# A change to a kernel

A Trainium2 kernel in raw Bass. Each change is traced through the code before it is run; then its result is given, and at the end why.

## The inputs

From the reference program:

~~~python
kernel_name = 'mk_gnn_resnorm_d2_gnn_r32_3bb84b'
~~~

The reference program's inputs, by name, type and shape:

~~~text
x: float32 [256, 768]
src: int32 [4096]
dst: int32 [4096]
L0_gnn_W1: float32 [768, 6144]
L0_gnn_a_src1: float32 [8, 768]
L0_gnn_a_dst1: float32 [8, 768]
L0_gnn_b1: float32 [6144]
L0_gnn_W2: float32 [6144, 768]
L0_gnn_a_src2: float32 [1, 768]
L0_gnn_a_dst2: float32 [1, 768]
L0_gnn_b2: float32 [768]
L1_gnn_W1: float32 [768, 1024]
L1_gnn_a_src1: float32 [4, 256]
L1_gnn_a_dst1: float32 [4, 256]
L1_gnn_b1: float32 [1024]
L1_gnn_g1: float32 [1024]
L1_gnn_be1: float32 [1024]
L1_gnn_Wr1: float32 [768, 1024]
L1_gnn_br1: float32 [1024]
L1_gnn_W2: float32 [1024, 768]
L1_gnn_a_src2: float32 [1, 768]
L1_gnn_a_dst2: float32 [1, 768]
L1_gnn_b2: float32 [768]
L1_gnn_g2: float32 [768]
L1_gnn_be2: float32 [768]
L1_gnn_Wr2: float32 [1024, 768]
L1_gnn_br2: float32 [768]
~~~

## The kernel

This version passes the check below. Parts that the changes do not touch are left out, as marked.

~~~python
from contextlib import ExitStack
import concourse.bass as bass
from concourse import mybir
ALU = mybir.AluOpType
ACT = mybir.ActivationFunctionType
F32 = mybir.dt.float32
F32R = mybir.dt.float32r
BF16 = mybir.dt.bfloat16
I32 = mybir.dt.int32
P = 128
N = 256
NT = N // P
D = 768
KD = D // P
H0 = 8
H1, C1 = 4, 256
HC = H1 * C1
KH = HC // P
E = 4096
ET = E // P
BANK = 512
SLOPE = 0.2
EPS = 1e-5
FAR = -1.0e30
CH = KD
# ... lines 26 to 30 left out
A_CONV2, A_GAT1A, A_GAT1B, A_GAT2 = H0, H0 + 1, H0 + 2, H0 + 3
HH = H1 // 2
HW = HH * C1
def block1_plan():
# ... lines 35 to 39 left out
    def group(what, part, k, width, who, slots, used):
# ... lines 41 to 45 left out
        for m, (slot, need) in enumerate(zip(slots, used)):
# ... lines 47 to 50 left out
            plan.append(dict(what=what, part=part, k=k + m, width=width, raw_group=g, raw_at=m * width,
                             first=m == 0, chunks=len(slots), free=free, full=16 * loads[g],
# ... lines 53 to 68 left out
    for i in range(0, 2 * KH, 2):
        slots, needs = [], []
        for j in (i, i + 1):
            slot = (j + 4) % CH
            slots.append(slot)
            if j < CH:
                lo, hi = D * slot // HW, (D * (slot + 1) - 1) // HW
# ... lines 76 to 81 left out
def build_gnn(nc, x, src, dst, b0_W1, b0_as1, b0_ad1, b0_b1, b0_W2, b0_as2, b0_ad2, b0_b2,
# ... lines 83 to 87 left out
    with ctx:
        def sb(name, shape, dt=F32):
            return ctx.enter_context(nc.sbuf_tensor(name, shape, dt))
        def sem(name):
            return ctx.enter_context(nc.semaphore(name))
        x_sb = sb("x_sb", [P, NT, D])
        xT_hi = sb("xT_hi", [P, KD, N], F32R)
        xT_lo = sb("xT_lo", [P, KD, N], F32R)
        counts = sb("counts", [P, NT, N])
        far = sb("far", [P, NT, N])
# ... lines 98 to 106 left out
        hs = sb("hs", [P, NT * HC])
        h_hi = sb("h_hi", [P, NT * HC], F32R)
        h_lo = sb("h_lo", [P, NT * HC], F32R)
# ... lines 110 to 112 left out
        zT_lo = sb("zT_lo", [P, KH, N], F32R)
        z = sb("z", [P, KH * N])
# ... lines 115 to 121 stand in the diff
        PAIRS = NT * H1
        a_s = sb("a_s", [P, PAIRS])
        a_d = sb("a_d", [P, PAIRS])
        a_d2 = sb("a_d2", [P, PAIRS])
# ... lines 126 to 131 stand in the diff
        rz = sb("rz", [P, PAIRS])
        stats = sb("stats", [P, NT, 2, 6])
# ... lines 134 to 148 left out
        ps = ctx.enter_context(nc.psum_tensor("ps", [P, 8 * BANK], F32))
        PROJ, ACC = 0, 3 * BANK
        S_AT, T_AT = 6 * BANK, 7 * BANK
        NAT_AT = [0, 6 * BANK]
        X1T_AT = [3 * BANK, 5 * BANK]
# ... lines 154 to 159 stand in the diff
        chunk_used = sem("chunk_used")
        first_loaded = sem("first_loaded")
# ... lines 162 to 166 left out
        att_loaded = sem("att_loaded")
# ... lines 168 to 179 left out
        far_done = sem("far_done")
        b1_ps = sem("b1_ps")
# ... lines 182 to 187 stand in the diff
        a_dst_done = sem("a_dst_done")
        scores_bc = sem("scores_bc")
        masked = sem("masked")
        top_done = sem("top_done")
        m_done = sem("m_done")
        bias_done = sem("bias_done")
        exps_done = sem("exps_done")
        emax_done = sem("emax_done")
        p_done = sem("p_done")
        rz_done = sem("rz_done")
        norm_done = sem("norm_done")
# ... lines 199 to 201 left out
        wt_ps = sem("wt_ps")
        wt_hi_done = sem("wt_hi_done")
# ... lines 204 to 210 stand in the diff
        nat_done = sem("nat_done")
        biased = sem("biased")
# ... lines 213 to 243 left out
        def slot_hi(c):
            return ring_hi[:, c * D:(c + 1) * D]
        def slot_lo(c):
            return ring_lo[:, c * D:(c + 1) * D]
        def raw_chunk(c):
            return raw[:, c // 2, (c % 2) * D:(c % 2 + 1) * D]
        def split_hi(eng, p, c, reused=True):
            if p is FIRST_PHASE and c == 0:
                eng.wait_ge(first_loaded, 16)
            elif c % 2 == 0 or p is FIRST_PHASE and c == 1:
                eng.wait_ge(raw_full[c // 2], 16 * p + 16)
            if reused:
                eng.wait_ge(chunk_used, CH * p + c - CH + 1)
            eng.activation(slot_hi(c), raw_chunk(c), ACT.Copy).then_inc(hi_done, 1)
# ... lines 258 to 263 left out
        def split_lo(eng, p, c):
            eng.wait_ge(hi_done, CH * p + c + 1)
            eng.tensor_tensor(slot_lo(c), raw_chunk(c), slot_hi(c).bitcast(F32), ALU.subtract)\
               .then_inc(lo_count(p, c)[0], 1)
        def split_hi1(eng, q):
            if q["first"]:
                eng.wait_ge(raw_full[q["raw_group"]], q["full"])
            eng.wait_ge(chunk_used, q["used"])
# ... lines 272 to 284 left out
        def heads_of(a):
            return HH if is_gat1(a) else 1
        def first_head(a):
            return HH * (a - A_GAT1A) if is_gat1(a) else 0
        def feat(t, a, i):
            if is_gat1(a):
                at = i * HC + (a - A_GAT1A) * HW
                return t[:, at:at + HW]
            return t[:, i * D:(i + 1) * D]
# ... lines 294 to 297 left out
        def source_at(a, i):
            if is_gat1(a):
                at = i * HC + (a - A_GAT1A) * HW
                return ps[:, at:at + HW]
            at = (ACC if isinstance(a, int) and a in (0, A_CONV2) else PROJ) + i * D
            return ps[:, at:at + D]
        def pT_at(a, k):
            return (2 - 2 * k + a - A_GAT1A) * BANK if is_gat1(a) else T_AT
# ... lines 306 to 318 stand in the diff
            return (t[:, k0:k1, i * P:(i + 1) * P],
                    ps[:, at:at + (k1 - k0) * P].rearrange("p (k n) -> p k n", n=P))
        def shift(i):
            at = NT * N + i * D
            return am[:].rearrange("p a b c -> p (a b c)")[:, at:at + D]
# ... lines 324 to 331 left out
        def scaled_late(a):
            return isinstance(a, int) and a >= A_CONV2
# ... lines 334 to 398 left out
        def _(pool):
# ... lines 400 to 408 left out
            def features_lo(a, tiles=range(NT)):
                for i in tiles:
                    pool.wait_ge(h_hi_done, 2 * a + i + 1)
                    pool.tensor_tensor(feat(h_lo, a, i), summed(a, i), feat(h_hi, a, i).bitcast(F32),
                                       ALU.subtract).then_inc(h_lo_done, 1)
            def phase_lo(p):
                for c in range(POOL_CH):
# ... lines 416 to 425 stand in the diff
                pool.tensor_tensor(x_sb[:, i, :], x_sb[:, i, :], rows_d[:, 3, :], ALU.add).then_inc(xb_done, 1)
            with pool.Fori(1, H0) as h:
# ... lines 428 to 463 left out
            pool.wait_ge(rows_loaded, 16 * 8)
            pool.tensor_tensor(rows_d[:, 2, :], rows_d[:, 2, :], rows_d[:, 3, :], ALU.add).then_inc(be_added, 1)
# ... lines 466 to 472 stand in the diff
                split_lo1(pool, q)
            features_lo(A_GAT2, tiles=(0,))
            for q in narrow[8:10]:
                split_lo1(pool, q)
            features_lo(A_GAT2, tiles=(1,))
# ... lines 478 to 483 left out
            pool.tensor_tensor(y1, y1, rows_d[:, 1, :], ALU.mult).then_inc(scaled, 1)
# ... lines 485 to 487 left out
        def _(act):
            def load_att(n, a_src, a_dst, width, reused=True):
                if reused:
                    act.wait_ge(a_dst_done, 2 * n)
                for half_at, v in ((0, a_src), (1, a_dst)):
                    act.dma_start(att[:, half_at * width:(half_at + 1) * width], v.partition_broadcast(P))\
                       .then_inc(att_loaded, 16)
# ... lines 495 to 502 left out
            for b in range(3):
                act.wait_ge(xT_ps, b + 1)
                act.activation(xT_hi[:, 2 * b:2 * b + 2, :].rearrange("p k n -> p (k n)"),
                               ps[:, (5 + b) * BANK:(6 + b) * BANK], ACT.Copy).then_inc(xT_hi_done, 1)
# ... lines 507 to 511 left out
            def features_copy(a, chunks, tile0=None, tiles=range(NT)):
                for i in tiles:
                    if i == 0 and tile0 is not None:
                        act.wait_ge(tile0_done, tile0)
# ... lines 516 to 527 stand in the diff
                act.activation(to, t, ACT.Identity, bias=offset[:, i:i + 1], scale=rstd[:, i:i + 1])\
                   .then_inc(act_normed, 1)
            y = [z[:, i * D:(i + 1) * D] for i in range(NT)]
            def exps(a):
                act.wait_ge(bias_done, 2 * a + 2)
                for k in range(first_head(a), first_head(a) + heads_of(a)):
                    for i in range(NT):
                        c = 2 * k + i
                        act.activation(e1[:, k, i, :], am[:, k, i, :], ACT.Exp, bias=bias1[:, c:c + 1])\
# ... lines 537 to 542 stand in the diff
                    at = pT_at(a, k)
                    act.activation(pT_hi[:, first_head(a) + k, :, :].rearrange("p j n -> p (j n)"),
                                   ps[:, at:at + 2 * N], ACT.Copy).then_inc(pT_hi_done, 1)
            def weights_tiles_hi(a):
# ... lines 547 to 611 stand in the diff
            head(H0 - 1, last=True)
            act.wait_ge(xb_done, NT)
            act.dma_start(rows_d[:, 3, :], b1_br2.partition_broadcast(P)).then_inc(rows_loaded, 16)
            def chunks_hi(first, end):
                for q in plan[first:end]:
# ... lines 617 to 627 left out
            for i in range(NT):
                for part in range(2):
                    act.wait_ge(x1T_ps, 2 * i + part + 1)
                    act.activation(*x1T_part(xT_hi, i, part), ACT.Copy).then_inc(x1T_hi_done, 1)
# ... lines 632 to 644 left out
            act.wait_ge(a_dst_done, before(A_GAT2))
            for half_at, v in ((0, b1_as2), (1, b1_ad2)):
                act.dma_start(att[:, half_at * D:(half_at + 1) * D], v[0:1, :].partition_broadcast(P))\
                   .then_inc(att_loaded, 16)
# ... lines 649 to 652 left out
            def h1_hi(half_at, i):
                act.wait_ge(h1T_ps, NT * half_at + i + 1)
                act.activation(*h1T_part(zT_hi, half_at, i), ACT.Copy).then_inc(h1T_hi_done, 1)
# ... lines 656 to 674 left out
        def _(pe):
            def pieces(i):
                return ((0, BANK, 0), (BANK, D, BANK)) if i == 0 else ((0, N, D), (N, D, 2 * BANK))
            def product(at, i, lhs_hi, lhs_lo, w_hi, w_lo, start, stop, bank2_wait=None, piece=None):
                last = None
                for n, (a, b) in enumerate(three(lhs_hi, lhs_lo, w_hi, w_lo)):
                    for lo, hi, to in pieces(i) if piece is None else pieces(i)[piece:piece + 1]:
                        if to == 2 * BANK and n == 0 and bank2_wait is not None:
                            pe.wait_ge(*bank2_wait)
                        last = pe.matmul(ps[:, at + to:at + to + hi - lo], a, b[:, lo:hi],
                                         start=start and n == 0 and to != D,
                                         stop=stop and n == PASSES - 1, skip_group_check=True)
                return last
            def chunk(p, c):
                pe.wait_ge(*lo_count(p, c))
            def node_tile(t, k, i):
                return t[:, k, i * P:(i + 1) * P]
            def keep_warm(times, at):
                for _ in range(times):
                    pe.matmul(ps[:, at:at + BANK], zeros[:, 0:P], zeros[:, :], start=True, stop=True)
# ... lines 695 to 703 stand in the diff
                    pe.wait_ge(z_lo_done, 3 * h + c // 2 + 1)
                chunk(p, c)
                for i in range(NT):
                    last = product(ACC, i, node_tile(zT_hi, c, i), node_tile(zT_lo, c, i),
                                   slot_hi(c), slot_lo(c), False, False)
                last.then_inc(chunk_used, 1)
            def scores(a):
                pe.wait_ge(a_src_done, before(a) + 2 * heads_of(a))
# ... lines 712 to 715 left out
                last.then_inc(scores_bc, 1)
            def weights(a):
                for k in range(heads_of(a)):
                    if scaled_late(a):
                        pe.wait_ge(p_done, before(a) + 2 * (k + 1))
                    else:
                        pe.wait_ge(norm_done, before(a) + 2 * (k + 1))
# ... lines 723 to 729 left out
            def weights_tiles(a):
                for i in range(NT):
                    pe.wait_ge(p_done, before(a) + i + 1)
                    for j in range(NT):
                        last = pe.transpose(ps[:, WT_AT[i] + j * P:WT_AT[i] + (j + 1) * P],
# ... lines 735 to 745 stand in the diff
                        for j in range(NT):
                            f = [feat(t, 0, j)[:, ch:ch + P] for t in (h_hi, h_lo)]
                            for n, (a, b) in enumerate(three(*f, pT_hi[:, 0, j, :], pT_lo[:, 0, j, :])):
                                last = pe.matmul(ps[:, at:at + N], a, b,
                                                 start=c == 0 and j == 0 and n == 0,
# ... lines 751 to 757 stand in the diff
                        w = [t[:, 0, j, i * P:(i + 1) * P] for t in (pT_hi, pT_lo)]
                        for n, (l, r) in enumerate(three(*w, feat(h_hi, a, j), feat(h_lo, a, j))):
                            for lo, hi in ((0, BANK), (BANK, D)):
                                last = pe.matmul(ps[:, NAT_AT[i] + lo:NAT_AT[i] + hi], l, r[:, lo:hi],
# ... lines 762 to 780 left out
            def count_edges():
                for i in range(NT):
                    for t in range(ET):
                        if i == 0 and t % per_home == 0:
                            pe.wait_ge(hot_done, 2 * (t + per_home))
                        last = pe.matmul(ps[:, (6 + i) * BANK:(6 + i) * BANK + N], hot(t, 1)[:, i * P:(i + 1) * P],
                                         hot(t, 0), start=t == 0, stop=t == ET - 1)
# ... lines 788 to 794 stand in the diff
                    pe.wait_ge(counts_copied, 2)
# ... lines 796 to 810 stand in the diff
                    accumulate(2 * h, h - 1, c)
                aggregate_T(h)
            rest_of_head(1)
            with pe.Fori(2, H0) as h:
# ... lines 815 to 820 left out
            for c in range(CH):
                if c % 2 == 0:
                    pe.wait_ge(z_lo_done, 3 * (H0 - 1) + c // 2 + 1)
                chunk(PHASES - 1, c)
                last = last_accumulate(c, 0)
# ... lines 826 to 835 stand in the diff
            keep_warm(15, idle)
            weights_tiles(A_CONV2)
            keep_warm(3, idle)
            aggregate(A_CONV2)
# ... lines 840 to 853 left out
            def wide_product(q, at, tiles=range(NT)):
# ... lines 855 to 862 left out
                if NT - 1 in tiles:
                    last.then_inc(chunk_used, 1)
# ... lines 865 to 872 left out
            for i in range(NT):
                for q in w1a:
# ... lines 875 to 878 left out
                    wide_product(q, 0, tiles=(i,))
            for q in w1b:
                if q["k"] == 1:
# ... lines 882 to 888 stand in the diff
                        for j in range(NT):
                            f = [feat(t, a, j)[:, k * C1:(k + 1) * C1] for t in (h_hi, h_lo)]
                            w = [t[:, first_head(a) + k, j, i * P:(i + 1) * P] for t in (pT_hi, pT_lo)]
                            for n, (l, r) in enumerate(three(*w, *f)):
# ... lines 893 to 902 left out
            def transpose_h1(half_at, i):
                pe.wait_ge(h1_done, NT * half_at + i + 1)
# ... lines 905 to 926 left out
            for q in w2[:H1_PART]:
                if q["k"] == 2:
                    transpose_h1(1, 0)
                narrow_product(q, 0, 1).then_inc(chunk_used, 1)
# ... lines 931 to 934 left out
                last = narrow_product(q, 0, 0)
            last.then_inc(tile0_done, 1)
# ... lines 937 to 943 stand in the diff
                if q["k"] == 1:
                    scores(A_GAT2)
# ... lines 946 to 949 left out
                last.then_inc(chunk_used, 1)
# ... lines 951 to 958 left out
            for q in wr2[H1_PART:]:
                narrow_product(q, 3 * BANK, 1, piece=0).then_inc(chunk_used, 1)
        @block.vector
        def _(dve):
            def input_lo(b):
                dve.wait_ge(xT_hi_done, b + 1)
                dve.tensor_tensor(xT_lo[:, 2 * b:2 * b + 2, :].rearrange("p k n -> p (k n)"),
                                  ps[:, (5 + b) * BANK:(6 + b) * BANK],
                                  xT_hi[:, 2 * b:2 * b + 2, :].rearrange("p k n -> p (k n)").bitcast(F32),
                                  ALU.subtract).then_inc(xT_lo_done, 1)
# ... lines 969 to 972 left out
            input_lo(1)
            input_lo(2)
# ... lines 975 to 981 stand in the diff
                    dve.tensor_scalar(hot(t, which), iota[:, :], edges_f[:, which, t:t + 1], None,
                                      ALU.is_equal).then_inc(hot_done, 1)
                if t == per_home - 1:
                    for c in range(POOL_CH, CH):
                        split_lo(dve, FIRST_PHASE, c)
            def dots(a, t, half_at, done, tiles=range(NT)):
                n = heads_of(a)
# ... lines 989 to 1002 stand in the diff
                   .then_inc(b2_added, 1)
            def both_dots(a, between=()):
                pairs = a + 1 if not isinstance(a, int) or a < A_GAT1B else a
                dve.wait_ge(att_loaded, 32 * pairs)
# ... lines 1007 to 1013 stand in the diff
                        for q in between if i == 0 else ():
                            split_lo1(dve, q)
                else:
                    dots(a, a_s, 0, a_src_done)
                    dots(a, a_d, 1, a_dst_done)
            def maxima(a):
                upto = before(a) + 2 * heads_of(a)
                first = first_head(a)
                small = slice(2 * first, 2 * (first + heads_of(a)))
                dve.wait_ge(a_dst_done, upto)
                dve.wait_ge(scores_bc, a + 1)
                dve.tensor_scalar(a_d2[:, small], a_d[:, small], SLOPE, None, ALU.mult)
                for k in range(heads_of(a)):
                    for i in range(NT):
                        c = 2 * (first + k) + i
                        dve.tensor_tensor_reduce(am[:, first + k, i, :], ps[:, s_at(a, k):s_at(a, k) + N],
                                                 far[:, i, :], 1.0, -3.0e38, ALU.add, ALU.max, mx[:, c:c + 1])\
# ... lines 1031 to 1048 stand in the diff
                        greater(g, k, i)
                    for i in range(NT):
# ... lines 1051 to 1066 stand in the diff
                dve.reciprocal(rz[:, small], zsum[:, small]).then_inc(rz_done, 1)
            def weights_lo(a):
                for k in range(heads_of(a)):
# ... lines 1070 to 1072 left out
                    dve.tensor_tensor(pT_lo[:, g, :, :].rearrange("p j n -> p (j n)"), ps[:, at:at + 2 * N],
                                      pT_hi[:, g, :, :].rearrange("p j n -> p (j n)").bitcast(F32),
                                      ALU.subtract).then_inc(pT_lo_done, 1)
            def weights_tiles_lo(a):
                for i in range(NT):
                    dve.wait_ge(wt_hi_done, tiles_before(a) + i + 1)
                    to, transposed = weights_tile(pT_lo, i)
                    dve.tensor_tensor(to, transposed, weights_tile(pT_hi, i)[0].bitcast(F32), ALU.subtract)\
# ... lines 1081 to 1104 stand in the diff
            both_dots(0)
            for i in range(NT):
                dve.wait_ge(counted, i + 1)
                dve.tensor_copy(counts[:, i, :], ps[:, (6 + i) * BANK:(6 + i) * BANK + N]).then_inc(counts_copied, 1)
            dve.wait_ge(counts_copied, NT)
            for i in range(NT):
                loops = counts[:, i, i * P:(i + 1) * P]
                dve.tensor_tensor(loops, loops, ident[:, :], ALU.add).then_inc(counts_done, 1)
# ... lines 1113 to 1138 stand in the diff
            def layer_mean(n, i, parts):
                dve.wait_ge(stats_done, parts)
# ... lines 1141 to 1148 left out
                else:
                    dve.tensor_scalar(ve[:, i:i + 1], mv[:, i, 1:2], EPS, None, ALU.add).then_inc(ve_done, 1)
# ... lines 1151 to 1163 left out
            dve.wait_ge(rz_done, A_CONV2 + 1)
# ... lines 1165 to 1169 left out
            for i in range(NT):
                dve.wait_ge(nat_done, i + 1)
                dve.scalar_tensor_tensor(y[i], ps[:, NAT_AT[i]:NAT_AT[i] + D], rz[:, i:i + 1], x_sb[:, i, :],
                                         ALU.mult, ALU.add).then_inc(biased, 1)
# ... lines 1174 to 1183 left out
            x1_lo(1, 1)
            def columns(half_at):
# ... lines 1186 to 1192 stand in the diff
                                      rows_hc[:, 3, columns(half_at)], ALU.add).then_inc(r_added, 1)
            both_dots(A_GAT1A, between=mine[3:6])
            maxima(A_GAT1A)
            normalise(A_GAT1A)
# ... lines 1197 to 1204 left out
            def biased_half(half_at, i):
                a = A_GAT1A + half_at
                dve.wait_ge(nat_done, 2 * NT + i + 1 - NT * (1 - half_at))
                for k in range(first_head(a), first_head(a) + HH):
                    dve.scalar_tensor_tensor(y1[i][:, k * C1:(k + 1) * C1],
                                             ps[:, i * HC + k * C1:i * HC + (k + 1) * C1],
                                             rz[:, 2 * k + i:2 * k + i + 1], rows_hc[:, 0, k * C1:(k + 1) * C1],
                                             ALU.mult, ALU.add).then_inc(biased, 1)
                dve.wait_ge(biased, NT + HH * (NT * half_at + i + 1))
                dve.bn_stats(stats[:, i, half_at, :], y1[i][:, columns(half_at)]).then_inc(stats_done, 1)
            dve.wait_ge(rz_done, A_GAT1A + 1)
# ... lines 1216 to 1219 left out
            dve.wait_ge(rz_done, A_GAT1B + 1)
            def h1_half(half_at, i):
                cols, n = columns(half_at), NT * half_at + i + 1
                t = y1[i][:, cols]
                dve.scalar_tensor_tensor(t, t, mv[:, i, 0:1], rows_hc[:, 1, cols],
                                         ALU.subtract, ALU.mult).then_inc(norm1, 1)
                dve.wait_ge(norm1, n)
                dve.wait_ge(rstd_done, NT + i + 1)
                dve.scalar_tensor_tensor(t, t, rstd[:, i:i + 1], rows_hc[:, 2, cols],
                                         ALU.mult, ALU.add).then_inc(norm2, 1)
                dve.wait_ge(norm2, n)
                dve.wait_ge(r_added, NT * half_at + i + 1)
                at = i * HC + half_at * HW
                dve.scalar_tensor_tensor(t, t, 0.0, hs[:, at:at + HW], ALU.max, ALU.add).then_inc(h1_done, 1)
            def h1_lo(half_at, i):
                dve.wait_ge(h1T_hi_done, NT * half_at + i + 1)
# ... lines 1236 to 1259 left out
            dve.wait_ge(rz_done, A_GAT2 + 1)
            dve.tensor_tensor(rz2[:, :], rz[:, 0:NT], rz[:, 0:NT], ALU.mult).then_inc(rz2_done, 1)
# ... lines 1262 to 1268 left out
            for i in range(NT):
# ... lines 1270 to 1277 left out
                else:
                    dve.wait_ge(scaled, 1)
                    dve.tensor_tensor(y[i], y[i], shift(i), ALU.add).then_inc(norm2, 1)
                dve.wait_ge(norm2, 2 * NT + i + 1)
                parts = (slice(0, D),) if i == 0 else (slice(N, D), slice(0, N))
                for n, cols in enumerate(parts):
# ... lines 1284 to 1287 left out
                    else:
                        dve.wait_ge(chunk_used, plan[-1]["n"] + 1)
# ... lines 1290 to 1300 left out
            for cols in OUT_HALVES:
                dve.tensor_scalar(x_sb[:, 1, cols], y[1][:, cols], mv[:, 1, 0:1], rstd[:, 1:2],
                                  ALU.subtract, ALU.mult).then_inc(out_ready, 1)
# ... lines 1304 to 1321 left out
~~~

## The check

Each version is built for the chip and then run in the instruction-level simulator with its race detector on. The run must end, and the outputs must be finite and agree with the reference within bounds. A version can fail by a data race, a semaphore race, a deadlock, NaN or inf, wrong values, a read of memory that it has not written, or a refusal by the build. The simulator fills memory that was never written with NaN and refuses most reads of bytes that still belong to an earlier tile. The race detector takes semaphore waits and drains, with what follows from them, as order. Queue order serves between TensorE's matmuls and transposes, except in the row-tile case below; on another engine it does not order a compute instruction's write after an earlier compute instruction's read, whatever the distance. It also counts as data races, when nothing orders them, two engines on one PSUM bank and 32-partition quadrant, reads included; two matmuls from different row tiles of one tiling mode into one bank and quadrant; and two Pool instructions in which different Q7 cores both read or both write the same 16 partitions, the cores being counted from each operand's start partition. A wait on an engine's compute instruction covers its earlier compute instructions. Most reads of SBUF or PSUM bytes last written under another tensor's name are refused, padding included.

## Change 1, to the kernel above

~~~diff
--- before.py
+++ after.py
@@ -115,7 +115,8 @@
         am = sb("am", [P, H1, NT, N])
         e1 = sb("e1", [P, H1, NT, N])
         e2 = sb("e2", [P, H1, NT, N])
-        b1_cols = sb("b1_cols", [P, H0 * KD])
+        b1_plus = sb("b1_plus", [P, H0 * KD])
+        b1_minus = sb("b1_minus", [P, H0 * KD])
         b1_rows = sb("b1_rows", [H0 * KD, P])
         rows_hc = sb("rows_hc", [P, 4, HC])
         rows_d = sb("rows_d", [P, 4, D])
@@ -126,6 +127,8 @@
         mx = sb("mx", [P, PAIRS])
         zc = sb("zc", [P, PAIRS])
         mm = sb("mm", [P, PAIRS])
+        cap1 = sb("cap1", [P, NT])
+        cap2 = sb("cap2", [P, NT])
         bias1 = sb("bias1", [P, PAIRS])
         bias2 = sb("bias2", [P, PAIRS])
         zsum = sb("zsum", [P, PAIRS])
@@ -154,6 +157,8 @@
         X1T_PARTS = [4, KD]
         H1_PART = KH // 2
         ELU_AT = [2 * BANK, 6 * BANK, 7 * BANK]
+        AM_AT = [T_AT, S_AT + N]
+        TOP_AT = T_AT + N
         raw_full = [sem(f"raw_full{g}") for g in range(RG)]
         hi_done = sem("hi_done")
         lo_by = {"pool": sem("lo_pool"), "dve": sem("lo_dve")}
@@ -182,6 +187,11 @@
         b1_ready = sem("b1_ready")
         xb_done = sem("xb_done")
         hs_done = sem("hs_done")
+        h_lo0_done = sem("h_lo0_done")
+        cap_done = sem("cap_done")
+        e_done = sem("e_done")
+        e_max_done = sem("e_max_done")
+        elu_relu = sem("elu_relu")
         h_hi_done = sem("h_hi_done")
         h_lo_done = sem("h_lo_done")
         a_src_done = sem("a_src_done")
@@ -204,7 +214,6 @@
         wt_lo_done = sem("wt_lo_done")
         agg_done = sem("agg_done")
         elu_exp = sem("elu_exp")
-        elu_neg = sem("elu_neg")
         z_done = sem("z_done")
         z_hi_done = sem("z_hi_done")
         z_lo_done = sem("z_lo_done")
@@ -306,13 +315,23 @@
         def s_at(a, k):
             return (a - A_GAT1A) * BANK + k * N if is_gat1(a) else S_AT
         def elu_at(h, q):
-            if isinstance(h, int) and h == 0:
-                return ELU_AT[(q + 1) % 3]
+            if isinstance(h, int) and h == 0 and q == 0:
+                return ACC
             return ELU_AT[q]
         def heads_before(a):
             return a if not isinstance(a, int) or a <= A_GAT1A else a + min(a - A_GAT1A, 2) * (HH - 1)
         def before(a):
             return 2 * heads_before(a)
+        def in_block0(a):
+            return not isinstance(a, int) or a < H0
+        def projected(h):
+            return CH if isinstance(h, int) and h == 0 else 2 * CH * h
+        def late(a):
+            return a - H0
+        def before_late(a):
+            return before(a) - 2 * H0
+        def am_at(i):
+            return ps[:, AM_AT[i]:AM_AT[i] + N]
         def x1T_part(t, i, part):
             k0, k1 = 0 if part == 0 else X1T_PARTS[0], X1T_PARTS[part]
             at = X1T_AT[i] + k0 * P
@@ -416,10 +435,8 @@
                     split_lo(pool, p, c)
             def head(h):
                 phase_lo(2 * h)
-                features_lo(h)
                 phase_lo(2 * h + 1)
             phase_lo(1)
-            features_lo(0)
             pool.wait_ge(b2_loaded, 16)
             pool.wait_ge(xT_ps, 3)
             for i in range(NT):
@@ -466,7 +483,7 @@
             pool.wait_ge(be_added, 1)
             pool.wait_ge(x1_done, 1)
             pool.wait_ge(act_normed, 1)
-            pool.wait_ge(exps_done, 2 * before(A_GAT2))
+            pool.wait_ge(exps_done, 2 * before_late(A_GAT2))
             for i in range(NT):
                 pool.tensor_tensor(shift(i), x_sb[:, i, :], rows_d[:, 2, :], ALU.add).then_inc(shifted, 1)
             for q in narrow[6:8]:
@@ -516,12 +533,16 @@
                     elif i == 0 or tile0 is not None:
                         act.wait_ge(chunk_used, chunks)
                     act.activation(feat(hs, a, i), source_at(a, i), ACT.Copy).then_inc(hs_done, 1)
+            def projected_hi(h):
+                act.wait_ge(a_dst_done, 2 * h + 2)
+                for i in range(NT):
+                    act.activation(feat(h_hi, h, i), source_at(h, i), ACT.Copy).then_inc(h_hi_done, 1)
             def features_hi(a, tiles=range(NT)):
                 for i in tiles:
                     if isinstance(a, int) and a == A_GAT2:
                         act.wait_ge(b2_added, i + 1)
                     else:
-                        act.wait_ge(hs_done, 2 * a + i + 1)
+                        act.wait_ge(hs_done, 2 * late(a) + i + 1)
                     act.activation(feat(h_hi, a, i), summed(a, i), ACT.Copy).then_inc(h_hi_done, 1)
             def layer_norm(n, i, to, t):
                 act.wait_ge(offset_done, ON_ACT.index((n, i)) + 1)
@@ -537,6 +558,12 @@
                            .then_inc(exps_done, 1)
                         act.activation(e2[:, k, i, :], am[:, k, i, :], ACT.Exp, bias=bias2[:, c:c + 1],
                                        scale=SLOPE).then_inc(exps_done, 1)
+            def exps0(h):
+                act.wait_ge(bias_done, 2 * h + 2)
+                for i in (1, 0):
+                    act.activation(e1[:, 0, i, :], am_at(i), ACT.Exp, bias=bias1[:, i:i + 1]).then_inc(e_done, 1)
+                    act.activation(am_at(i), am_at(i), ACT.Exp, bias=bias2[:, i:i + 1], scale=SLOPE)\
+                       .then_inc(e_done, 1)
             def weights_hi(a):
                 for k in range(heads_of(a)):
                     act.wait_ge(pT_ps, pT_before(a) + k + 1)
@@ -547,65 +574,57 @@
                 for i in range(NT):
                     act.wait_ge(wt_ps, tiles_before(a) + i + 1)
                     act.activation(*weights_tile(pT_hi, i), ACT.Copy).then_inc(wt_hi_done, 1)
-            def elu(h, first=False):
+            def elu(h):
                 for q in range(3):
                     act.wait_ge(agg_done, 3 * h + q + 1)
-                    if not first:
-                        act.wait_ge(z_lo_done, 3 * h + q - 2)
                     for c in range(2):
                         t = 2 * q + c
                         at = elu_at(h, q) + c * N
-                        act.activation(z[:, t * N:(t + 1) * N], ps[:, at:at + N], ACT.Exp,
-                                       bias=b1_cols[:, bass.ds(KD * h + t, 1)]).then_inc(elu_exp, 1)
+                        act.activation(z[:, t * N:(t + 1) * N], ps[:, at:at + N], ACT.Relu,
+                                       bias=b1_minus[:, bass.ds(KD * h + t, 1)], scale=-1.0).then_inc(elu_relu, 1)
                     if q >= 1:
                         elu_hi(h, q - 1)
+                    act.wait_ge(elu_relu, 6 * h + 2 * q + 2)
+                    pair = z[:, 2 * q * N:(2 * q + 2) * N]
+                    act.activation(pair, pair, ACT.Exp, scale=-1.0).then_inc(elu_exp, 1)
                 elu_hi(h, 2)
             def elu_hi(h, q):
                 act.wait_ge(z_done, 6 * h + 2 * q + 2)
+                at = elu_at(h, q)
                 act.activation(zT_hi[:, 2 * q:2 * q + 2, :].rearrange("p k n -> p (k n)"),
-                               z[:, 2 * q * N:(2 * q + 2) * N], ACT.Copy).then_inc(z_hi_done, 1)
+                               ps[:, at:at + 2 * N], ACT.Copy, bias=-1.0).then_inc(z_hi_done, 1)
             def att_for(h, last=False):
                 if last:
                     load_att(h, b0_as2[0:1, :], b0_ad2[0:1, :], D)
                 else:
                     load_att(h, att_row(b0_as1, h), att_row(b0_ad1, h), D)
             def softmax_and_elu(h, last=False):
-                for c in (0, 1):
-                    split_hi(act, 2 * h + 1, c)
+                projected_hi(h)
+                exps0(h)
                 att_for(h + 1, last)
-                exps(h)
-                for c in (2, 3):
+                for c in range(4):
                     split_hi(act, 2 * h + 1, c)
                 weights_hi(h)
                 for c in (4, 5):
                     split_hi(act, 2 * h + 1, c)
                 elu(h)
             def head(h, last=False):
-                for c in range(CH - 1):
+                for c in range(CH):
                     split_hi(act, 2 * h, c)
-                features_copy(h, 2 * CH * h)
-                split_hi(act, 2 * h, CH - 1)
-                features_hi(h)
                 softmax_and_elu(h, last)
-            for c in range(4):
+            for c in range(CH):
                 split_hi(act, 1, c)
-            features_copy(0, CH)
-            for c in (4, 5):
-                split_hi(act, 1, c)
-            features_hi(0)
+            projected_hi(0)
             att_for(1)
             for c in (0, 1, 2):
                 split_hi(act, 2, c)
-            exps(0)
+            exps0(0)
             split_hi(act, 2, 3)
             weights_hi(0)
-            act.wait_ge(h_lo_done, 2)
-            features_copy(1, 2 * CH)
-            act.wait_ge(b1_ready, 1)
-            elu(0, first=True)
+            act.wait_ge(b1_ready, 2)
+            elu(0)
             split_hi(act, 2, 4)
             split_hi(act, 2, 5)
-            features_hi(1)
             softmax_and_elu(1)
             with act.Fori(2, H0 - 1) as h:
                 head(h)
@@ -695,9 +714,11 @@
             def project_chunk(p, h, c, loop=False, at=PROJ):
                 chunk(p, c)
                 for i in range(NT):
-                    wait = (z_done, 6 * h - 4) if c == 0 and i == 1 and loop else None
-                    last = product(at, i, node_tile(xT_hi, c, i), node_tile(xT_lo, c, i),
-                                   slot_hi(c), slot_lo(c), c == 0, c == CH - 1, wait)
+                    by_piece = c == 0 and i == 1 and loop
+                    for piece in (0, 1) if by_piece else (None,):
+                        wait = (z_lo_done, 3 * h - 2) if by_piece else None
+                        last = product(at, i, node_tile(xT_hi, c, i), node_tile(xT_lo, c, i),
+                                       slot_hi(c), slot_lo(c), c == 0, c == CH - 1, wait, piece=piece)
                 last.then_inc(chunk_used, 1)
             def accumulate(p, h, c):
                 if c % 2 == 0:
@@ -735,11 +756,9 @@
                                             e2[:, 0, i, j * P:(j + 1) * P], ident[:, :])
                     last.then_inc(wt_ps, 1)
             def aggregate_T(h):
-                pe.wait_ge(h_lo_done, 2 * h + 2)
+                pe.wait_ge(h_lo0_done, 2 * h + 2)
                 pe.wait_ge(pT_lo_done, h + 1)
                 for q in range(3):
-                    if elu_at(h, q) == ELU_AT[0] and isinstance(h, int) and h == 0:
-                        pe.wait_ge(hs_done, 4)
                     for c in range(2):
                         ch = (2 * q + c) * P
                         at = elu_at(h, q) + c * N
@@ -751,7 +770,7 @@
                                                  stop=j == NT - 1 and n == PASSES - 1, skip_group_check=True)
                     last.then_inc(agg_done, 1)
             def aggregate(a):
-                pe.wait_ge(h_lo_done, 2 * a + 2)
+                pe.wait_ge(h_lo_done, 2 * late(a) + 2)
                 for i in range(NT):
                     pe.wait_ge(wt_lo_done, tiles_before(a) + i + 1)
                     for j in range(NT):
@@ -788,7 +807,7 @@
                     last.then_inc(counted, 1)
             for c in range(CH):
                 if c == 0:
-                    pe.wait_ge(b1_ready, 1)
+                    pe.wait_ge(b1_ready, 2)
                 if c == 2:
                     count_edges()
                 if c == 3:
@@ -796,15 +815,19 @@
                     scores(0)
                 project_chunk(1, 1, c)
             weights(0)
-            pe.wait_ge(hs_done, NT)
-            for b in range(3):
+            def clear_acc(b):
                 pe.matmul(ps[:, ACC + b * BANK:ACC + (b + 1) * BANK], zeros[:, 0:P], zeros[:, :],
                           start=True, stop=False, skip_group_check=True)
+            pe.wait_ge(h_lo0_done, NT)
+            clear_acc(1)
+            clear_acc(2)
             aggregate_T(0)
+            pe.wait_ge(z_lo_done, 1)
+            clear_acc(0)
             def rest_of_head(h):
                 for c in range(CH):
-                    if c == 2:
-                        pe.wait_ge(z_done, 6 * h)
+                    if c == 1:
+                        pe.wait_ge(z_lo_done, 3 * h)
                         scores(h)
                     if c == 5:
                         weights(h)
@@ -826,10 +849,10 @@
             last.then_inc(tile0_done, 1)
             for c in range(CH):
                 last_accumulate(c, 1, piece=1)
-            pe.wait_ge(hs_done, 2 * A_CONV2 + 1)
+            pe.wait_ge(hs_done, 2 * late(A_CONV2) + 1)
             for c in range(CH):
                 last_accumulate(c, 1, piece=0).then_inc(chunk_used, 1)
-            pe.wait_ge(z_done, 6 * H0)
+            pe.wait_ge(z_lo_done, 3 * H0)
             idle = PROJ
             keep_warm(8, idle)
             scores(A_CONV2)
@@ -882,7 +905,7 @@
                     scores(A_GAT1A)
                 wide_product(q, 0)
             def aggregate_half(a):
-                pe.wait_ge(h_lo_done, 2 * a + 2)
+                pe.wait_ge(h_lo_done, 2 * late(a) + 2)
                 pe.wait_ge(pT_lo_done, pT_before(a) + HH)
                 for i in range(NT):
                     for k in range(HH):
@@ -937,7 +960,7 @@
             pe.wait_ge(h1T_lo_done, 4)
             for q in w2[H1_PART:]:
                 narrow_product(q, 0, 1, piece=1)
-            pe.wait_ge(hs_done, 2 * A_GAT2 + 1)
+            pe.wait_ge(hs_done, 2 * late(A_GAT2) + 1)
             for q in w2[H1_PART:]:
                 narrow_product(q, 0, 1, piece=0).then_inc(chunk_used, 1)
             for q in wr2[:H1_PART]:
@@ -975,7 +998,8 @@
             dve.wait_ge(edges_loaded, 32)
             dve.tensor_copy(edges_f[:, :, :], edges[:, :, :]).then_inc(edges_cast, 1)
             dve.wait_ge(b1_ps, 1)
-            dve.tensor_copy(b1_cols[:, :], ps[:, BANK:BANK + H0 * KD]).then_inc(b1_ready, 1)
+            dve.tensor_scalar(b1_plus[:, :], ps[:, BANK:BANK + H0 * KD], 1.0, None, ALU.add).then_inc(b1_ready, 1)
+            dve.tensor_scalar(b1_minus[:, :], ps[:, BANK:BANK + H0 * KD], -1.0, None, ALU.mult).then_inc(b1_ready, 1)
             dve.wait_ge(edges_cast, 2)
             for t in range(ET):
                 for which in range(2):
@@ -989,14 +1013,18 @@
                 w, row = (C1, HC) if n > 1 else (D, D)
                 junk = (e1, e2)[half_at][:].rearrange("p a b c -> p (a b c)")
                 for i in tiles:
-                    if half_at == 0:
-                        dve.wait_ge(hs_done, 2 * a + i + 1)
+                    if half_at == 0 and in_block0(a):
+                        dve.wait_ge(chunk_used, projected(a))
+                    elif half_at == 0:
+                        dve.wait_ge(hs_done, 2 * late(a) + i + 1)
+                    of = source_at(a, i) if in_block0(a) else feat(hs, a, i)
                     for k in range(first_head(a), first_head(a) + n):
                         at = (k * NT + i) * w if n > 1 else i * D
                         dve.tensor_tensor_reduce(junk[:, at:at + w],
-                                                 feat(hs, a, i)[:, (k - first_head(a)) * w:(k - first_head(a) + 1) * w],
+                                                 of[:, (k - first_head(a)) * w:(k - first_head(a) + 1) * w],
                                                  att[:, half_at * row + k * w:half_at * row + (k + 1) * w],
-                                                 1.0, 0.0, ALU.mult, ALU.add, t[:, 2 * k + i:2 * k + i + 1])\
+                                                 1.0 - SLOPE if in_block0(a) and half_at else 1.0, 0.0,
+                                                 ALU.mult, ALU.add, t[:, 2 * k + i:2 * k + i + 1])\
                            .then_inc(done, 1)
             def add_b2(i):
                 dve.tensor_tensor(summed(A_GAT2, i), feat(hs, A_GAT2, i), rows_d[:, 0, :], ALU.add)\
@@ -1007,7 +1035,7 @@
                 if isinstance(a, int) and a in (A_CONV2, A_GAT1A, A_GAT2):
                     for i in range(NT):
                         if a == A_GAT2 and i == 0:
-                            dve.wait_ge(hs_done, 2 * a + 1)
+                            dve.wait_ge(hs_done, 2 * late(a) + 1)
                             add_b2(0)
                         dots(a, a_s, 0, a_src_done, tiles=(i,))
                         dots(a, a_d, 1, a_dst_done, tiles=(i,))
@@ -1031,18 +1059,18 @@
                            .then_inc(masked, 1)
                 dve.wait_ge(masked, upto)
                 dve.tensor_tensor(zc[:, small], mx[:, small], a_d[:, small], ALU.add).then_inc(top_done, 1)
-                dve.wait_ge(top_done, a + 1)
+                dve.wait_ge(top_done, late(a) + 1)
                 dve.scalar_tensor_tensor(mm[:, small], zc[:, small], SLOPE, zc[:, small], ALU.mult, ALU.max)\
                    .then_inc(m_done, 1)
-                dve.wait_ge(m_done, a + 1)
+                dve.wait_ge(m_done, late(a) + 1)
                 dve.tensor_tensor(bias1[:, small], a_d[:, small], mm[:, small], ALU.subtract).then_inc(bias_done, 1)
                 dve.tensor_tensor(bias2[:, small], a_d2[:, small], mm[:, small], ALU.subtract).then_inc(bias_done, 1)
             def normalise(a):
                 def greater(g, k, i):
-                    dve.wait_ge(exps_done, 2 * before(a) + 4 * k + 2 * (i + 1))
+                    dve.wait_ge(exps_done, 2 * before_late(a) + 4 * k + 2 * (i + 1))
                     dve.tensor_tensor(e1[:, g, i, :], e1[:, g, i, :], e2[:, g, i, :], ALU.max)\
                        .then_inc(emax_done, 1)
-                by_tile = scaled_late(a) and heads_of(a) == 1
+                by_tile = heads_of(a) == 1
                 for k in range(heads_of(a)):
                     g = first_head(a) + k
                     for i in () if by_tile else range(NT):
@@ -1051,16 +1079,47 @@
                         c = 2 * g + i
                         if by_tile:
                             greater(g, k, i)
-                        dve.wait_ge(emax_done, before(a) + 2 * k + i + 1)
+                        dve.wait_ge(emax_done, before_late(a) + 2 * k + i + 1)
                         dve.scalar_tensor_tensor(e2[:, g, i, :], e1[:, g, i, :], 1.0, counts[:, i, :], ALU.mult,
                                                  ALU.mult, accum_out=zsum[:, c:c + 1]).then_inc(p_done, 1)
-                if scaled_late(a):
-                    return
-                inverse_sums(a)
-                dve.wait_ge(rz_done, a + 1)
+            def dots0(h):
+                dve.wait_ge(att_loaded, 32 * (h + 1))
+                dots(h, a_s, 0, a_src_done)
+                dots(h, a_d, 1, a_dst_done, tiles=(0,))
+                dve.wait_ge(scores_bc, h + 1)
+                dots(h, a_d, 1, a_dst_done, tiles=(1,))
+            def masked_maxima(h):
                 for i in range(NT):
-                    dve.tensor_scalar(am[:, 0, i, :], e2[:, 0, i, :], rz[:, i:i + 1], None,
-                                      ALU.mult).then_inc(norm_done, 1)
+                    dve.tensor_tensor_reduce(am_at(i), ps[:, S_AT:S_AT + N], far[:, i, :], 1.0, -3.0e38,
+                                             ALU.add, ALU.max, ps[:, TOP_AT + i:TOP_AT + i + 1]).then_inc(masked, 1)
+                dve.wait_ge(masked, 2 * h + 2)
+                dve.wait_ge(a_dst_done, 2 * h + 2)
+                top = ps[:, TOP_AT:TOP_AT + NT]
+                d = a_d[:, 0:NT]
+                dve.scalar_tensor_tensor(cap1[:, :], top, -SLOPE, d, ALU.mult, ALU.add).then_inc(cap_done, 1)
+                dve.scalar_tensor_tensor(cap2[:, :], top, -1.0, d, ALU.mult, ALU.subtract).then_inc(cap_done, 1)
+                dve.wait_ge(cap_done, 2 * h + 2)
+                dve.scalar_tensor_tensor(bias1[:, 0:NT], top, -1.0, cap1[:, :], ALU.mult, ALU.min)\
+                   .then_inc(bias_done, 1)
+                dve.scalar_tensor_tensor(bias2[:, 0:NT], top, -SLOPE, cap2[:, :], ALU.mult, ALU.min)\
+                   .then_inc(bias_done, 1)
+            def projected_lo(h):
+                dve.wait_ge(h_hi_done, 2 * h + NT)
+                for i in range(NT):
+                    dve.tensor_tensor(feat(h_lo, h, i), source_at(h, i), feat(h_hi, h, i).bitcast(F32),
+                                      ALU.subtract).then_inc(h_lo0_done, 1)
+            def normalised(h):
+                for n, i in enumerate((1, 0)):
+                    dve.wait_ge(e_done, 4 * h + 2 * n + 2)
+                    dve.tensor_tensor(am_at(i), am_at(i), e1[:, 0, i, :], ALU.max).then_inc(e_max_done, 1)
+                    dve.wait_ge(e_max_done, 2 * h + n + 1)
+                    dve.scalar_tensor_tensor(am_at(i), am_at(i), 1.0, counts[:, i, :], ALU.mult, ALU.mult,
+                                             accum_out=zsum[:, i:i + 1]).then_inc(p_done, 1)
+                inverse_sums(h)
+                dve.wait_ge(rz_done, h + 1)
+                for i in range(NT):
+                    dve.tensor_scalar(am[:, 0, i, :], am_at(i), rz[:, i:i + 1], None, ALU.mult)\
+                       .then_inc(norm_done, 1)
             def inverse_sums(a):
                 dve.wait_ge(p_done, before(a) + 2 * heads_of(a))
                 small = slice(2 * first_head(a), 2 * (first_head(a) + heads_of(a)))
@@ -1081,24 +1140,22 @@
                        .then_inc(wt_lo_done, 1)
             def elu(h):
                 for q in range(3):
-                    pair = z[:, 2 * q * N:(2 * q + 2) * N]
-                    dve.wait_ge(elu_exp, 6 * h + 2 * q + 2)
-                    dve.tensor_scalar(pair, pair, 1.0, -1.0, ALU.min, ALU.add).then_inc(elu_neg, 1)
-                    dve.wait_ge(elu_neg, 3 * h + q + 1)
+                    dve.wait_ge(elu_exp, 3 * h + q + 1)
                     for c in range(2):
                         t = 2 * q + c
-                        dve.scalar_tensor_tensor(z[:, t * N:(t + 1) * N],
-                                                 ps[:, elu_at(h, q) + c * N:elu_at(h, q) + (c + 1) * N],
-                                                 b1_cols[:, bass.ds(KD * h + t, 1)], z[:, t * N:(t + 1) * N],
+                        at = elu_at(h, q) + c * N
+                        dve.scalar_tensor_tensor(ps[:, at:at + N], ps[:, at:at + N],
+                                                 b1_plus[:, bass.ds(KD * h + t, 1)], z[:, t * N:(t + 1) * N],
                                                  ALU.add, ALU.max).then_inc(z_done, 1)
                     if q >= 1:
                         elu_lo(h, q - 1)
                 elu_lo(h, 2)
             def elu_lo(h, q):
                 dve.wait_ge(z_hi_done, 3 * h + q + 1)
+                at = elu_at(h, q)
                 hi = zT_hi[:, 2 * q:2 * q + 2, :].rearrange("p k n -> p (k n)")
-                dve.tensor_tensor(zT_lo[:, 2 * q:2 * q + 2, :].rearrange("p k n -> p (k n)"),
-                                  z[:, 2 * q * N:(2 * q + 2) * N], hi.bitcast(F32), ALU.subtract)\
+                dve.scalar_tensor_tensor(zT_lo[:, 2 * q:2 * q + 2, :].rearrange("p k n -> p (k n)"),
+                                         ps[:, at:at + 2 * N], -1.0, hi.bitcast(F32), ALU.add, ALU.subtract)\
                    .then_inc(z_lo_done, 1)
             for c in range(POOL_CH, CH):
                 split_lo(dve, 1, c)
@@ -1113,26 +1170,25 @@
             dve.wait_ge(counts_done, NT)
             dve.tensor_scalar(far[:, :, :], counts[:, :, :], 0.0, FAR, ALU.is_equal, ALU.mult).then_inc(far_done, 1)
             dve.wait_ge(far_done, 1)
-            def softmax_and_elu(h, phase=None, dotted=False):
-                if not dotted:
-                    both_dots(h)
-                maxima(h)
+            def softmax_and_elu(h, phase=None):
+                dots0(h)
+                masked_maxima(h)
                 if phase is not None:
                     split_lo(dve, phase, CH - 1)
-                normalise(h)
+                projected_lo(h)
+                normalised(h)
                 weights_lo(h)
                 for c in range(POOL_CH, CH):
                     split_lo(dve, 2 * h + 1, c)
                 elu(h)
-            maxima(0)
-            normalise(0)
+            dve.wait_ge(scores_bc, 1)
+            masked_maxima(0)
+            projected_lo(0)
+            normalised(0)
             weights_lo(0)
-            dve.wait_ge(att_loaded, 32 * 2)
-            dots(1, a_s, 0, a_src_done)
             elu(0)
             split_lo(dve, 2, POOL_CH)
-            dots(1, a_d, 1, a_dst_done)
-            softmax_and_elu(1, phase=2, dotted=True)
+            softmax_and_elu(1, phase=2)
             with dve.Fori(2, H0) as h:
                 split_lo(dve, 2 * h, POOL_CH)
                 softmax_and_elu(h, phase=2 * h)
@@ -1186,7 +1242,7 @@
                 return slice(half_at * HW, (half_at + 1) * HW)
             def residual(half_at):
                 dve.wait_ge(chunk_used, plan[(3 + half_at) * KD - 1]["n"] + 1)
-                dve.wait_ge(h_lo_done, 2 * (A_GAT1A + half_at) + 2)
+                dve.wait_ge(h_lo_done, 2 * late(A_GAT1A + half_at) + 2)
                 for i in range(NT):
                     at = 4 * BANK + i * HC + half_at * HW
                     dve.tensor_tensor(hs[:, at - 4 * BANK:at - 4 * BANK + HW], ps[:, at:at + HW],
~~~

### Trace

1. Hunks in the diff's order.
 - SBUF: `b1_cols` becomes `b1_plus` and `b1_minus`; `cap1` and `cap2` are new, `[P, 2]`.
 - PSUM constants: `AM_AT` is the first half of bank 7 and the second half of bank 6; `TOP_AT` is the second half of bank 7.
 - Semaphores: `h_lo0_done`, `cap_done`, `e_done`, `e_max_done`, `elu_relu` are added; `elu_neg` goes.
 - `elu_at(0, 0)` becomes bank 3; otherwise banks 2, 6, 7. Helpers `late`, `before_late`, `projected`, `am_at`.
 - Pool: block-0 `features_lo` calls are removed.
 - ACT: `projected_hi`, `exps0`, a Relu/Exp `elu`, `elu_hi` reading PSUM with bias -1, and reordered splits.
 - PE: piecewise projection, `clear_acc`, and waits on `h_lo0_done` and `z_lo_done`.
 - DVE: dots read PSUM; `masked_maxima`, `projected_lo`, `normalised`; `elu` writes PSUM in place.
 - Late layers: `hs_done`, `h_lo_done`, `exps_done`, `top_done`, `m_done` and `emax_done` are counted from `A_CONV2`.

2. `b1_plus` and `b1_minus`: both are written from bank 1, raising `b1_ready` to 2. PE waits for 2 before phase 1 writes banks 0 to 2, and ACT waits for 2 before `elu(0)`. DVE reads `b1_plus` after `elu_exp`, which follows. Both are written before they are read.

3. Head 0 projection: `projected(0)` is 6, and `source_at(0, i)` is banks 3 to 5. DVE dots read them while PE works on banks 0 to 2 and on counts in banks 6 and 7. ACT then waits `a_dst_done` 2 and writes `h_hi`; DVE waits `h_hi_done` 2 and writes `h_lo`. PE waits `h_lo0_done` 2 before clearing banks 4 and 5 and aggregating into bank 3. It then waits `z_lo_done` 1, the release of bank 3, before `clear_acc(0)`. The banks are handed over in order.

4. Head h in general: `projected(h)` is 12h, so 12 at head 1, 24 at head 2 and 84 at head 7, the count through phase 2h-1. Does `dots0` deadlock on `scores_bc`? Scores need `a_src_done`, raised before that wait, and `z_lo_done` 3h from the previous head. Chunk 0 of phase 2h is split by ACT before `projected_hi(h)`. PE therefore reaches `scores(h)`; nothing there waits on the second `a_dst_done`.

5. Scores against ELU banks: `scores(h)` writes bank 6 only after all three `z_lo_done` of head h-1. `masked_maxima` writes banks 7 and 6 after `scores_bc`, so the previous ELU reads of those banks are ordered through PE. Each reduce has one PSUM tensor input, with `far` in SBUF. The outputs are fp32, a 4-byte dtype, as the Trainium skill's PSUM page requires of VectorE writes. The Trainium skill does not say whether this instruction's reduction output may lie in PSUM; nothing printed refuses it.

6. Arithmetic: `a_d` holds 0.8d. `bias1 = min(-top, 0.8d - 0.2top)` equals d - max(top+d, 0.2(top+d)). `bias2 = min(-0.2top, -top - 0.8d)` equals 0.2d minus the same maximum. For ELU, exp(-relu(-(x+b))) is exp(min(x+b, 0)); the maximum with x+b+1, less 1, gives ELU. Values agree.

7. `exps0(h)`, line by line. For i = 1 ACT issues `act.activation(e1[:, 0, i, :], am_at(i), ACT.Exp, bias=bias1...)`, which reads PSUM columns S_AT+256 to S_AT+511. The very next line, `act.activation(am_at(i), am_at(i), ACT.Exp, bias=bias2...)`, writes those same 256 columns. Is the write ordered after the first instruction's read? The first raises `e_done` to 4h+1, but ACT never waits on `e_done`; the sole waiter is DVE, at 4h+2 and 4h+4. The only preceding ACT wait is `bias_done` 2h+2, before both. For i = 0 the same pair hits bank 7 columns 0 to 255 with no wait between.

8. Could something else order that pair? ACT is strict FIFO in start, but the check states that queue order on an engine other than TensorE does not order a write after an earlier read, whatever the distance. No drain stands there. The former `exps` wrote both results to `e1` and `e2` and only read `am`, so it had no such pair. At h = 0 `e_done` values 1 and 3 pass unseen by ACT; h = 7 behaves likewise at 29 and 31. The write after read is unordered every time.

9. The DVE side of these bytes: `normalised` waits `e_done` 4h+2 for tile 1 and works in bank 6 while ACT is in bank 7; then 4h+4 for tile 0. The maximum is followed by a wait on `e_max_done`, the product by `p_done` in `inverse_sums`. Both are ordered, and no two engines meet in one bank.

10. New ELU: Relu writes two slices of `z`; `wait_ge(elu_relu, 6h+2q+2)` precedes the in-place Exp. DVE waits `elu_exp` 3h+q+1, updates the bank in place, and ACT waits both `z_done`. `elu_lo` waits `z_hi_done`. Removed: ACT's wait on `z_lo_done`. Reuse of `z` is covered by `elu_hi(h-1, 2)` waiting on `z_done`, after which nothing else reads `z`. Overwriting `zT_hi` is covered by `agg_done`, which PE raises after the previous accumulation.

11. Projection into bank 2 waits `z_lo_done` 3h-2, the q = 0 release of head h-1. Banks 0 and 1 are free since `aggregate_T(h-1)` waited `h_lo0_done` 2h. Weights in bank 7 wait `norm_done`, after the last read of `am_at(0)`.

12. Late counts: `hs_done` starts at zero, and conv2 expects 1 and 2; `exps_done` and `emax_done` use `before_late`, starting at 0. `h_hi_done` has 16 from block 0, and Pool's `2 * a + i + 1` at a = 8 wants 17. These match. Some users of these semaphores may lie in omitted lines.

13. Weighing: synchronisation, values and space show no certain fault apart from `exps0`. Its in-place Exp overwrites PSUM that the preceding ACT instruction reads, with no wait on `e_done`, first at head 0. No deadlock precedes it. The forecast is a reported data race; the reserve is for an omitted line or a builder rule on the PSUM reduction output.

Verdict before the run: it fails with a data race (chance of passing: 14 in 100).

### Result

The version passed the check. It also gave the right result on a Trainium2 chip.

## Why change 1 passed

A near version failed with a data race:

~~~text
PsumBankConflict: PSUM bank conflict (core 0): DVE READ(ps) and the earlier Activation READ(ps) both use PSUM bank 4, partitions 0-31, and nothing orders them: the earlier instruction is Activation instruction #24 and engine DVE is only synchronized with Activation instructions through #23.
Prior Instruction I-427 : ACT Activation out=[dt.float32r@h_hi_set+768:[[2048, 128], [1, 768]]] in=[dt.float32@ps_set+2304:[[4096, 128], [1, 768]], 0, 1, 0] func=ActivationFunctionType.Copy  update:S[h_hi_done]++1
[cut]
~~~

From that version to this one:

~~~diff
--- before.py
+++ after.py
@@ -1105,6 +1105,6 @@
                    .then_inc(bias_done, 1)
             def projected_lo(h):
+                dve.wait_ge(h_hi_done, 2 * h + NT)
                 for i in range(NT):
-                    dve.wait_ge(h_hi_done, 2 * h + i + 1)
                     dve.tensor_tensor(feat(h_lo, h, i), source_at(h, i), feat(h_hi, h, i).bitcast(F32),
                                       ALU.subtract).then_inc(h_lo0_done, 1)
~~~

The near version broke in `projected_lo(h)`. For head 0, `source_at` puts tile 0 at `ps` columns 1536 to 2303 and tile 1 at 2304 to 3071. Bank 4 is columns 2048 to 2559, so both tiles use it. In `projected_hi`, ACT copies tile 0 and then tile 1, each raising `h_hi_done`.

The near version waited `2 * h + i + 1`. At i = 0 that is 1, so DVE could read tile 0 while ACT still read tile 1. The message names the ACT copy: input `ps_set+2304`, output `h_hi_set+768`, bank 4, read against read. The DVE side is likely the i = 0 subtraction. Here `dve.wait_ge(h_hi_done, 2 * h + NT)` needs 2 first, so both copies are over.

The deciding rule is in the check and the Trainium skill's PSUM page: two engines on one bank and quadrant conflict, reads included.

The pair in `exps0` was not reported. Likely reason: the second activation itself reads exactly the columns it overwrites, one element stream in place, behind a first activation that read the same ones. The run does not name the rule. The skill calls ACT strict FIFO, and the chip run gave the right result.

The trace in hindsight. Step 8 went wrong. It took "does not order a write after an earlier read" as certain to fire on the pair in step 7, "The write after read is unordered every time". The quoted lines are right: no wait on `e_done` stands between the two activations. What went unweighed is that the second has `am_at(i)` as both input and output, with the same columns, so it must itself read what the first read. That printed shape should have lowered the certainty; the check's wording alone does not settle the exemption, and no separate run isolates it.

Step 3 found the decisive wait, "DVE waits `h_hi_done` 2", but closed with a general hand-over and never computed that 768-column tiles share bank 4. Tile 1 starts at 2304, inside bank 4, which would have shown why 1 is too little and 2 enough. Step 13's forecast repeats step 8's error: it rested on a pair that was not reported.

To carry over. When two engines take turns on PSUM tiles whose width is not a whole number of banks, compute the bank each tile ends and starts in, and check that the wait covers the other engine's access to the neighbouring tile, reads included.
